# A change to a kernel

A Trainium2 kernel in raw Bass. Each change is traced through the code before it is run; then its result is given, and at the end why.

## The inputs

From the reference program:

~~~python
kernel_name = 'mk_gnn_ffn_d1_gnn_r8_0d09bc'
_drawn_inputs = setup_inputs
def setup_inputs(seed: int=0):
    np.random.seed(seed)
    _w = jnp.asarray
    def _rec_inputs():
        import jax
        import jax.numpy as jnp
        _gk = jax.random.key(seed)
        x = -0.000125 + 0.9999 * jax.random.normal(jax.random.fold_in(_gk, 1), (8192, 512), jnp.float32)
        src = jax.random.randint(jax.random.fold_in(_gk, 2), (131072,), 0, 8192, jnp.int32)
        dst = jax.random.randint(jax.random.fold_in(_gk, 3), (131072,), 0, 8192, jnp.int32)
        _o = jnp.argsort(dst, stable=True)
        src = src[_o]
        dst = dst[_o]
        edge_weight = jax.random.uniform(jax.random.fold_in(_gk, 12), (131072,), jnp.float32, 0.0, 0.999998)
        return (x, src, dst, edge_weight)
    x, src, dst, edge_weight = _rec_inputs()
    def _L0_gnn_setup():
        import jax, jax.numpy as jnp
        import numpy as np
        N_NODES = 8192
        N_EDGES = 65536
        FEAT_DIM = 512
        EMBED_DIM = 512
        key = jax.random.key(seed)
        k1, k2, k3, k4, k5 = jax.random.split(key, 5)
        x = jax.random.normal(k1, (N_NODES, FEAT_DIM), dtype=jnp.float32)
        limit = float(np.sqrt(6.0 / (EMBED_DIM + FEAT_DIM)))
        weight = jax.random.uniform(k2, (EMBED_DIM, FEAT_DIM), dtype=jnp.float32, minval=-limit, maxval=limit)
        row = jax.random.randint(k3, (N_EDGES,), 0, N_NODES, dtype=jnp.int64)
        col = jax.random.randint(k4, (N_EDGES,), 0, N_NODES, dtype=jnp.int64)
        vals = jax.random.uniform(k5, (N_EDGES,), dtype=jnp.float32)
        return {'x': x, 'weight': weight, 'row': row, 'col': col, 'vals': vals}
    _L0_gnn_all = _L0_gnn_setup()
    _L0_gnn_in = {k: v for k, v in _L0_gnn_all.items() if k in ('weight',)}
    del _L0_gnn_all
    def _L0_ffn_setup():
        import jax, jax.numpy as jnp
        import numpy as np
        MARK_AX = 0
        OP_MUL = 1
        OPCODE_BASE = 2
        ALU_LO, ALU_HI = (64, 80)
        AX_CARRY_LO, AX_CARRY_HI = (96, 112)
        OUTPUT_LO, OUTPUT_HI = (128, 144)
        NIB_A, NIB_B, RESULT, OP_START = (0, 1, 2, 3)
        GE_DIM = 160
        N_POS = 8
        N_LAYERS = 7
        OPCODE = 27
        def _decode_nibble(x16):
            return jnp.argmax(x16 > 0.5, axis=-1).astype(x16.dtype)
        key = jax.random.key(seed)
        k1, k2, k3 = jax.random.split(key, 3)
        x_bd = jax.random.uniform(k1, (4, 1024, 512), dtype=jnp.float32)
        W = jax.random.normal(k2, (N_LAYERS, GE_DIM, GE_DIM), dtype=jnp.float32) * 0.05
        b = jax.random.normal(k3, (N_LAYERS, GE_DIM), dtype=jnp.float32) * 0.01
        return {'x_bd': x_bd, 'W': W, 'b': b}
    _L0_ffn_all = _L0_ffn_setup()
    _L0_ffn_in = {k: v for k, v in _L0_ffn_all.items() if k in ('W', 'b')}
    del _L0_ffn_all
    return {'x': x, 'src': src, 'dst': dst, 'edge_weight': edge_weight, 'L0_gnn_weight': _L0_gnn_in['weight'], 'L0_ffn_W': _L0_ffn_in['W'], 'L0_ffn_b': _L0_ffn_in['b']}
def setup_inputs(seed=0):
    import zlib
    import numpy as np
    out = dict(_drawn_inputs(seed))
    spreads = {}
    factors = {}
    for name, (base, spread) in spreads.items():
        noise = np.random.default_rng([zlib.crc32(name.encode()), seed]).standard_normal(out[name].shape)
        drawn = base * np.exp(spread * noise) if base else spread * noise
        out[name] = jnp.asarray(drawn.astype(out[name].dtype))
    for name, factor in factors.items():
        out[name] = (out[name] * factor).astype(out[name].dtype)
    return out
~~~

## The kernel

This version passes the check below. Parts that the changes do not touch are left out, as marked.

~~~python
from contextlib import ExitStack
import concourse.bass as bass
from concourse import mybir
F32 = mybir.dt.float32
I32 = mybir.dt.int32
I16 = mybir.dt.int16
U16 = mybir.dt.uint16
BF16 = mybir.dt.bfloat16
ALU = mybir.AluOpType
ACT = mybir.ActivationFunctionType
AX_X = mybir.AxisListType.X
def gnn_ffn(nc, x, src, dst, edge_weight, gnn_w, ffn_w, ffn_b, out):
    P = 128
    N, D = x.shape
    E = src.shape[0]
    T = N // P
    KD = D // P
    HALVES = 2
    NC = E // (P * HALVES)
    NS = NC + T - 1
    NSP = NC + T
    AHEAD = 8
    CH = HALVES * NC
    KEY = 13
    QB = (NC * P).bit_length() - 1
    RING = 8
    SR = 8
    AGG = 4
    BEHIND = 2
    TURN_SLOTS = 6
    FFN_AT = 16
    LOADS = 16
    LT = T // LOADS
    L, G = ffn_w.shape[0], ffn_w.shape[1]
    GH = G // 2
    GP = 96
    LH = L - 2
    NT = 4
    QUARTERS = 4
    QT = T // QUARTERS
    SLOTS = QT * P
    GROUPS = QT // NT
    NH = 8
    FIRST_PACK = 2
    GS = 216
    PASSES = -(-SLOTS // GS)
    MARK_AX, OP_MUL, OPVAL = 0, 1, 2 + 27
    IN_A, IN_B, IN_OP, RESULT = 0, 1, 3 + 27, 2
    NIB0, OUT0 = 64, 128
    EPS = 1e-5
    MAGIC = float(3 << 22)
    assert N == 1 << KEY and 1 << QB == NC * P and NC == D and T == 64
    def sort_slots():
        yield "pack", 0, 0
        for k in range(1, QB + 1):
            if k > 7:
                yield "turn", k, 0
                for _ in range(TURN_SLOTS):
                    yield "rest", k, 0
                yield "turned", k, 0
            yield "flip", k, 0
            for j in reversed(range(min(k, 7) if k <= 7 else 7, k) if k > 7 else range(k)):
                yield "keys", k, j
                yield "weights", k, j
            if 7 < k < QB:
                yield "turn", k, 1
                for _ in range(TURN_SLOTS):
                    yield "rest", k, 1
                yield "turned", k, 1
                for j in reversed(range(7)):
                    yield "keys", k, j
                    yield "weights", k, j
        yield "index", 0, 0
        yield "source", 0, 0
        for what in ("maxima", "counts", "rows"):
            yield what + " summed", 0, 0
            for _ in range(TURN_SLOTS):
                yield "rest", 0, 0
            yield what, 0, 0
    TURNS = 2 * (QB - 7) - 1
    assert sum(what == "turn" for what, _, _ in sort_slots()) == TURNS
    def tile_after_turn():
        at, tiles = -8.0, []
        for what, k, _ in sort_slots():
            at += {"pack": 2.0, "flip": 0.4, "keys": 1.1, "weights": 0.9, "turned": 4.0}.get(what, 0.0)
            if what == "turn":
                tiles.append(min(T - 1, max(0, int(at / 4.4))))
        return tiles
    TURN_TILE = tile_after_turn()
    ctx = ExitStack()
    with ctx:
        def sb(name, shape, dt=F32):
            return ctx.enter_context(nc.sbuf_tensor(name, shape, dt))
        def sem(name):
            return ctx.enter_context(nc.semaphore(name))
        h_dram = nc.dram_tensor("h_rows", [N, D], F32, kind="Internal").ap()
        x1 = sb("x1", [P, T, D])
        EARLY = 2 * LH * 2 * GP + 4 * GP + 4 * 2 * GS
        AT_S = RING * D
        AT_EARLY = AT_S + SR * P
        AT_IOTA = AT_EARLY + EARLY
        AT_DATA = AT_IOTA + N // 2
        AT_SORT = AT_DATA + HALVES * 3 * NC
        AT_TAB = AT_SORT + 3 * NC + NC // 2
        REGION = AT_TAB + NSP + (NC + T) // 2
        region = sb("region", [P, REGION])
        def carver(start, end):
            at = [start]
            def carve(n, dt=F32):
                at[0] += n
                assert at[0] <= end, (at[0], end)
                v = region[:, at[0] - n:at[0]]
                return v if dt == F32 else v.bitcast(dt)
            return carve
        carve = carver(0, AT_IOTA)
        w_load = carve(KD * D).rearrange("p (k f) -> p k f", k=KD)
        wT = carve(KD * D).rearrange("p (k f) -> p k f", k=KD)
        xT = carve(2 * D).rearrange("p (s k n) -> p s k n", s=2, k=KD)
        h_out = carve(4 * D).rearrange("p (s f) -> p s f", s=4)
        junk = carve(D).bitcast(BF16).rearrange("p (s f) -> p s f", s=2)
        gathered = region[:, 0:AT_S].rearrange("p (s f) -> p s f", s=RING)
        spread = region[:, AT_S:AT_EARLY].rearrange("p (s n) -> p s n", s=SR)
        carve = carver(AT_EARLY, AT_IOTA)
        all_fwT = carve(2 * LH * 2 * GP)[0:GP, :]
        fwT = all_fwT.rearrange("p (h l e) -> p h l e", h=2, l=LH)
        all_fw_in = carve(4 * GP)[0:GP, :]
        fw_in = all_fw_in.rearrange("p (s e) -> p s e", s=2)
        act_f = carve(4 * 2 * GS)[0:GP, :].rearrange("p (b h n) -> p b h n", b=2, h=2)
        fw_load = act_f.rearrange("p b h n -> p (b h n)")[0:GH, 0:2 * LH * G].rearrange("p (h l d) -> p h l d", h=2, l=LH)
        iota_n = region[:, AT_IOTA:AT_DATA].bitcast(I16)
        carve = carver(AT_DATA, AT_SORT)
        dst_i = [carve(NC, I32) for _ in range(HALVES)]
        src_f = [carve(NC) for _ in range(HALVES)]
        weight = [carve(NC) for _ in range(HALVES)]
        carve = carver(AT_SORT, AT_TAB)
        keys = [carve(NC), carve(NC)]
        rest = carve(NC + NC // 2)
        swaps = [rest[:, i * NC // 2:(i + 1) * NC // 2].bitcast(I32) for i in range(2)]
# ... lines 139 to 166 left out
        carve = carver(AT_IOTA, AT_DATA)
        wide = max(SLOTS + P, PASSES * GS)
        both = carve(wide)
        packed = both[0:GP, :]
# ... lines 171 to 181 left out
        before = sb("before", [P, P])
# ... lines 183 to 204 left out
        psum = ctx.enter_context(nc.psum_tensor("psum", [P, 8 * D], F32))
        def bank(i, n=1):
            return psum[:, i * D:(i + n) * D]
        XT_BANK, LOW_BANK, COUNT_BANK, KEY_BANK, WEIGHT_BANK = 4, 4, 5, 6, 7
        s_w = sem("w_loaded")
        s_edge = [[sem(f"{what}_loaded{g}") for what in ("src", "dst", "weight")] for g in range(HALVES)]
        s_x = [sem(f"x_loaded{i}") for i in range(LOADS)]
        s_const = sem("constants")
        s_v = sem("vector_steps")
# ... lines 214 to 224 left out
        s_mean = sem("x_means_known")
        s_sd, s_rstd = sem("x_deviations"), sem("x_deviations_inverted")
        s_tr, s_tev, s_mm, s_hev = sem("x_transposed"), sem("xT_ready"), sem("multiplied"), sem("h_evacuated")
        s_hst = [sem(f"h_stored{u}") for u in range(4)]
# ... lines 229 to 262 left out
        def counters(eng, *names):
            found = [ctx.enter_context(eng.register(name)) for name in names]
            for register in found:
                eng.reg_mov(register, 0)
            return found
        def at_least(eng, semaphore, value):
            if not (isinstance(value, int) and value == 0):
                eng.wait_ge(semaphore, value)
        def row_of(g):
            return slice(32 * g, 32 * g + 1)
        def placed(eng, walk, g, i):
            first_t, last_t = max(0, i - NC + 1), min(T - 1, i)
            k = 2 * (i % AHEAD)
            return (eng.snap(walk[k], min_val=g * T + 1 + first_t, max_val=g * T + 1 + last_t),
                    eng.snap(walk[k + 1], min_val=g * NC + 1 + i - last_t, max_val=g * NC + 1 + i - first_t))
        SORT_STEPS = {"pack": 2, "flip": 1, "keys": 3, "weights": 3}
        def progress(turn):
            steps = turns = buffer = 0
            for what, _, _ in sort_slots():
                if what == "turn":
                    if turns == turn:
                        break
                    turns += 1
                steps += SORT_STEPS.get(what, 0)
                buffer ^= what == "weights"
            return steps, buffer
        def normalise(eng, h):
            t = slice(h * QT, (h + 1) * QT)
            def wide(a, n):
                return a[:, t].unsqueeze(2).to_broadcast([P, QT, n])
            eng.tensor_tensor(nib, x1[:, t, NIB0:NIB0 + 64], wide(all_mean, 64), ALU.subtract)
            eng.tensor_tensor(picks[:, :, 0:2], x1[:, t, MARK_AX:MARK_AX + 2], wide(all_mean, 2), ALU.subtract)
            eng.tensor_tensor(picks[:, :, 2:3], x1[:, t, OPVAL:OPVAL + 1], wide(all_mean, 1), ALU.subtract
                              ).then_inc(s_norm, 1)
            eng.wait_ge(s_norm, 2 * h + 1)
            eng.tensor_tensor(picks, picks, wide(all_rstd, 3), ALU.mult)
            eng.tensor_tensor(nib, nib, wide(all_rstd, 64), ALU.mult).then_inc(s_norm, 1)
        @block.sync
        def _(sp):
            def load_edges(g):
                for to, given, done_by in zip((src_f[g].bitcast(I32), dst_i[g], weight[g]), (src, dst, edge_weight), s_edge[g]):
                    sp.dma_start(to, given.rearrange("(g p t) -> g p t", g=HALVES, p=P)[g]).then_inc(done_by, 16)
            def load_x(i):
                n = T // LOADS
                sp.dma_start(x1[:, i * n:(i + 1) * n, :],
                             x[i * n * P:(i + 1) * n * P, :].rearrange("(t p) f -> p t f", p=P)).then_inc(s_x[i], 16)
            load_edges(0)
            sp.dma_start(w_load, gnn_w.rearrange("(k p) f -> p k f", p=P)).then_inc(s_w, 16)
            for i in range(LOADS):
                load_x(i)
            load_edges(1)
# ... lines 314 to 316 left out
            def load_ffn():
                sp.wait_ge(s_fz, 4)
                for h in range(2):
                    sp.dma_start(fw_load[:, h, :, :], ffn_w[1:L - 1, h * GH:(h + 1) * GH, :].rearrange("l e d -> e l d")
                                 ).then_inc(s_fw, 16)
                with nc.allow_non_contiguous_dma(reason="columns of the first layer, and the biases: a few hundred words"):
                    for r, s, c in ((0, 0, IN_A), (2, 0, IN_B), (4, 0, IN_OP), (1, 1, IN_A), (3, 1, IN_B), (4, 1, IN_OP)):
                        for h in range(2):
# ... lines 325 to 333 left out
            def landed(c):
                sp.wait_ge(s_gat[c % RING], 16 * (c // RING + 1))
                sp.sem_inc(s_landed, 1)
            def free(c):
                g, i = divmod(c, NC)
                if i == 0:
                    sp.wait_ge(s_tab, g + 1)
                if i % AHEAD == 0:
                    sp.reg_load(ends, chunk_end[row_of(g), i:i + AHEAD])
                sp.wait_ge(s_done, ends[i % AHEAD])
                sp.sem_inc(s_free, 1)
# ... lines 345 to 352 left out
            def store_hots(h):
                for k in range(h * (QT // NH), (h + 1) * (QT // NH)):
                    t = slice(k * NH, (k + 1) * NH)
                    sp.wait_ge(s_hot, k + 1)
                    sp.dma_start(out_v[:, t, 0:late], x1[:, t, 0:late]).then_inc(s_out, 16)
# ... lines 358 to 366 left out
        def _(pool):
# ... lines 368 to 382 left out
            for c in range(CH):
# ... lines 384 to 388 left out
                pool.indirect_dma_start(
                    gathered[:, (c + 1) % RING, :], None, h_dram,
                    bass.IndirectOffsetOnAxis(ap=dst_i[g][:, i:i + 1], axis=0),
                ).then_inc(s_gat[c % RING], 16)
# ... lines 393 to 400 left out
        def _(act):
# ... lines 402 to 404 left out
            def row_sum(a, func, bias, into):
                if sums[0] > 1:
                    act.wait_ge(s_sum, sums[0] - 1)
                act.activation(junk[:, sums[0] % 2, :], a, func, bias=bias, accum_out=into).then_inc(s_sum, 1)
                sums[0] += 1
            for k in range(KD):
                row_sum(w_load[:, k, :], ACT.Copy, 0.0, w_sum[:, k:k + 1])
            act.wait_ge(s_sum, sums[0])
            act.activation(w_sum[:, KD:2 * KD], w_sum[:, 0:KD], ACT.Copy, scale=-1.0 / D).then_inc(s_wmean, 1)
            act.wait_ge(s_wmean, 1)
            for k in range(KD):
                act.activation(w_load[:, k, :], w_load[:, k, :], ACT.Identity, bias=w_sum[:, KD + k:KD + k + 1]
                               ).then_inc(s_wc, 1)
            def x_sums(n):
                act.wait_ge(s_x[n // LT], 16)
                row_sum(x1[:, n, :], ACT.Copy, 0.0, x_sum[:, n:n + 1])
            def x_means(b):
                act.wait_ge(s_sum, sums[0])
                act.activation(x_neg[:, b * LT:(b + 1) * LT], x_sum[:, b * LT:(b + 1) * LT], ACT.Copy, scale=-1.0 / D
                               ).then_inc(s_mean, 1)
                act.wait_ge(s_mean, b + 1)
            def x_squares(n):
                row_sum(x1[:, n, :], ACT.Square, x_neg[:, n:n + 1], x_sq[:, n:n + 1])
            def x_deviations(b):
                act.wait_ge(s_sum, sums[0])
                act.activation(x_sd[:, b * LT:(b + 1) * LT], x_sq[:, b * LT:(b + 1) * LT], ACT.Sqrt, bias=eps[:, 0:1],
                               scale=1.0 / D).then_inc(s_sd, 1)
            def w_out(k):
                act.wait_ge(s_wtr, k + 1)
                act.activation(wT[:, k, :], bank(k), ACT.Copy).then_inc(s_wev, 1)
            def xT_out(n):
                act.wait_ge(s_tr, n + 1)
                if n >= 2:
                    act.wait_ge(s_mm, n - 1)
                act.activation(xT[:, n % 2, :, :].rearrange("p k n -> p (k n)"), bank(XT_BANK + n % 2), ACT.Copy
                               ).then_inc(s_tev, 1)
            def h_rows_out(n):
                act.wait_ge(s_mm, n + 1)
                if n % LT == 0:
                    act.wait_ge(s_rstd, n // LT + 1)
                if n >= 4:
                    act.wait_ge(s_hst[n % 4], 16 * (n // 4))
                act.activation(h_out[:, n % 4, :], bank(n % 4), ACT.Copy, scale=x_rstd[:, n:n + 1]).then_inc(s_hev, 1)
            def turn_out(turn):
                buffer = progress(turn)[1]
                act.wait_ge(s_turn_k[0], turn + 1)
                act.activation(keys[buffer], bank(KEY_BANK), ACT.Copy).then_inc(s_key_in[0], 1)
                act.wait_ge(s_turn_w[0], turn + 1)
                act.activation(weight[0], bank(WEIGHT_BANK), ACT.Copy).then_inc(s_wgt_in[0], 1)
            act.wait_ge(s_v, 1)
            for n in range(LT):
                x_sums(n)
            for k in range(KD):
                w_out(k)
            x_means(0)
            for n in range(LT):
                x_squares(n)
            x_deviations(0)
            for n in range(LT, 2 * LT):
                x_sums(n)
            x_means(1)
            for n in range(T):
                xT_out(n)
                if n:
                    h_rows_out(n - 1)
                    for turn in range(TURNS):
                        if TURN_TILE[turn] == n - 1:
                            turn_out(turn)
                if n + LT < T:
                    x_squares(n + LT)
                if n + 2 * LT < T:
                    x_sums(n + 2 * LT)
                if n % LT == LT - 1:
                    if n + LT < T:
                        x_deviations(n // LT + 1)
                    if n + 2 * LT < T:
                        x_means(n // LT + 2)
            h_rows_out(T - 1)
            for turn in range(TURNS):
                if TURN_TILE[turn] == T - 1:
                    turn_out(turn)
            def seed(u):
                if u >= AGG:
                    act.wait_ge(s_agg, u - AGG + 1)
                act.activation(bank((u + 1) % AGG), x1[:, u % T, :], ACT.Copy).then_inc(s_seed, 1)
            ends = counters(act, *[f"tile_end{k}" for k in range(AHEAD)])
            act.wait_ge(s_hev, T)
            for u in range(AGG):
                seed(u)
            for u in range(HALVES * T):
                g, n = divmod(u, T)
                if n == 0:
                    act.wait_ge(s_tab, g + 1)
                if n % AHEAD == 0:
                    act.reg_load(ends, tile_end[row_of(g), n:n + AHEAD])
                act.wait_ge(s_const, 7)
                act.wait_ge(s_done, ends[n % AHEAD])
                if g < HALVES - 1:
                    act.activation(x1[:, n, :], bank((u + 1) % AGG), ACT.Copy).then_inc(s_agg, 1)
                else:
                    act.activation(x1[:, n, :], bank((u + 1) % AGG), ACT.Copy, accum_out=all_sum[:, n:n + 1]).then_inc(s_agg, 1)
                if u + AGG < HALVES * T:
                    seed(u + AGG)
                if g == HALVES - 1:
                    act.wait_ge(s_agg, u + 1)
                    if n:
                        act.wait_ge(s_ev, 2 * n)
                    act.activation(neg_mean[:, :], all_sum[:, n:n + 1], ACT.Copy, scale=-1.0 / D).then_inc(s_ev, 1)
                    act.wait_ge(s_ev, 2 * n + 1)
                    act.activation(bank(LOW_BANK), x1[:, n, :], ACT.Square, bias=neg_mean[:, 0:1],
                                   accum_out=all_sq[:, n:n + 1]).then_inc(s_ev, 1)
            act.wait_ge(s_ev, 2 * T)
            go, = counters(act, "act_live")
            act.activation(all_sd[:, :], all_sq[:, :], ACT.Sqrt, bias=eps[:, 0:1], scale=1.0 / D).then_inc(s_alldev, 1)
            act.wait_ge(s_fwt, 1)
            for l in range(LH):
                for h in range(2):
                    last = act.activation(fwT[0:GH, h, l, :].rearrange("p (s e) -> p s e", s=2)[:, :, 0:GH],
                                          psum[0:GH, l * D + h * G:l * D + (h + 1) * G].rearrange("p (s e) -> p s e", s=2),
                                          ACT.Copy)
                last.then_inc(s_fwe, 1)
            act.wait_ge(s_fb, 16 * 5)
            base = [ctx.enter_context(act.register(f"abase{i}")) for i in range(NT)]
            layers, single = counters(act, "layers_wanted", "act_alone")
            def pack_tiles(h, g):
                act.wait_ge(s_place, h + 1)
                act.reg_load(base, starts[0:1, h, g * NT:(g + 1) * NT])
                act.wait_ge(s_pk, h * GROUPS + g + 1)
                for i in range(NT):
                    b = act.snap(base[i], min_val=0, max_val=SLOTS)
                    at_least(act, s_pke, h * QT + g * NT + i)
                    act.activation(packed[0:5, bass.ds(b, P)], bank(5 + 2 * (g % 2))[0:5, i * P:(i + 1) * P], ACT.Copy
                                   ).then_inc(s_pke, 1)
            def layers_of_pass(between):
                for l in range(L - 1):
                    act.reg_add(layers, layers, 1)
                    for e in range(2):
                        act.wait_ge(s_fs[e], layers)
                        act.activation(act_f[:, l % 2, e, :], bank(2 * (l % 2) + e)[0:GP, 0:2 * GS], ACT.Relu,
                                       bias=bias[:, e, l:l + 1]).then_inc(s_fa[e], 1)
                    if l in between:
                        with act.If_ne(single, 0):
                            pack_tiles(*between[l])
# ... lines 548 to 563 left out
        def _(dve):
            steps = [0]
            def step(ins):
                steps[0] += 1
                ins.then_inc(s_v, 1)
                dve.wait_ge(s_v, steps[0])
            step(dve.memset(eps[:, :], EPS))
            dve.wait_ge(s_const, 2)
            dve.tensor_copy(part_f[:, :], part_i[:, :])
            step(dve.tensor_scalar(odd_i[:, :], part_i[:, :], 1, None, ALU.bitwise_and))
            step(dve.tensor_scalar(odd_sign[:, 1:2], odd_i[:, :], 2.0, -1.0, ALU.mult, ALU.add))
            step(dve.tensor_scalar(odd_sign[:, 0:1], odd_sign[:, 1:2], -1.0, None, ALU.mult))
            def sort_edges(g):
                done = turns = now = half = 0
                def pairs(a, j):
                    v = a.rearrange("p (b s d) -> p b s d", s=2, d=1 << (j if j < 7 else j - 7))
                    return v[:, :, 0, :], v[:, :, 1, :]
                def single(a, j):
                    return a.rearrange("p (b d) -> p b d", d=1 << (j if j < 7 else j - 7))
                for what, k, j in sort_slots():
                    if what == "pack":
                        dve.wait_ge(s_edge[g][0], 16)
                        dve.tensor_scalar(keys[1].bitcast(I32), src_f[g].bitcast(I32), KEY, 0x3C000000,
                                          ALU.logical_shift_left, ALU.bitwise_or).then_inc(s_sort[g], 1)
                        dve.wait_ge(s_edge[g][1], 16)
                        dve.wait_ge(s_sort[g], 1)
                        dve.tensor_tensor(keys[0].bitcast(I32), keys[1].bitcast(I32), dst_i[g], ALU.bitwise_or
                                          ).then_inc(s_sort[g], 1)
                        dve.wait_ge(s_edge[g][2], 16)
                        done += 2
                    elif what == "flip":
                        a = keys[now]
                        dve.wait_ge(s_sort[g], done)
                        if k == 1:
                            v = a.rearrange("p (b q) -> p b q", q=4)[:, :, 2:4]
                            dve.tensor_scalar(v, v, -1.0, None, ALU.mult).then_inc(s_sort[g], 1)
                        elif k < 7:
                            u = 1 << (k - 1)
                            v = a.rearrange("p (b q) -> p b q", q=4 * u)[:, :, u:3 * u]
                            dve.tensor_scalar(v, v, -1.0, None, ALU.mult).then_inc(s_sort[g], 1)
                        elif k == 7:
                            v = a.rearrange("p (b s q) -> p b s q", s=2, q=64)
                            dve.tensor_scalar(v[:, :, 0, :], v[:, :, 0, :], odd_sign[:, 0:1], None, ALU.mult)
                            dve.tensor_scalar(v[:, :, 1, :], v[:, :, 1, :], odd_sign[:, 1:2], None, ALU.mult
                                              ).then_inc(s_sort[g], 1)
                        else:
                            u = 1 << (k - 8)
                            v = a.rearrange("p (b q) -> p b q", q=min(4 * u, NC))[:, :, u:min(3 * u, NC)]
                            dve.tensor_scalar(v, v, -1.0, None, ALU.mult).then_inc(s_sort[g], 1)
                        done += 1
                        dve.wait_ge(s_sort[g], done)
                    elif what == "keys":
                        low, high = pairs(keys[now], j)
                        to_low, to_high = pairs(keys[1 - now], j)
                        low_w, high_w = pairs(weight[g], j)
                        swap = single(swaps[half], j)
# ... lines 620 to 626 left out
                        dve.wait_ge(s_sort[g], done + 1)
                        dve.tensor_tensor(to_low, low, high, ALU.min).then_inc(s_sort[g], 1)
                        done += 3
                    elif what == "weights":
                        dve.wait_ge(s_sort[g], done - 1)
                        dve.copy_predicated(low_w, swap, high_w).then_inc(s_sort[g], 1)
                        dve.wait_ge(s_sort[g], done)
                        dve.tensor_tensor(to_high, low, high, ALU.max).then_inc(s_sort[g], 1)
                        dve.wait_ge(s_sort[g], done + 1)
                        dve.copy_predicated(high_w, swap, kept).then_inc(s_sort[g], 1)
                        done += 3
                        now = 1 - now
                        half = 1 - half
                    elif what == "turned":
                        turns += 1
                        if g == 0:
                            dve.wait_ge(s_key_in[g], turns)
                        else:
                            dve.wait_ge(s_turn_k[g], turns)
                            dve.tensor_copy(keys[now], bank(KEY_BANK)).then_inc(s_key_in[g], 1)
                            dve.wait_ge(s_turn_w[g], turns)
                            dve.tensor_copy(weight[g], bank(WEIGHT_BANK)).then_inc(s_wgt_in[g], 1)
                            dve.wait_ge(s_key_in[g], turns)
                    elif what == "index":
                        dve.wait_ge(s_sort[g], done)
                        dve.tensor_scalar(dst_i[g], keys[now].bitcast(I32), N - 1, None, ALU.bitwise_and
                                          ).then_inc(s_index, 1)
                    elif what == "source":
                        src_i = keys[1 - now].bitcast(I32)
                        step(dve.tensor_scalar(src_i, keys[now].bitcast(I32), KEY, N - 1,
                                               ALU.logical_shift_right, ALU.bitwise_and))
                        dve.tensor_copy(src_f[g], src_i).then_inc(s_fin[g], 1)
                    elif what == "maxima":
                        dve.wait_ge(s_stair[g], 1)
                        step(dve.tensor_reduce(top_f[:, :], bank(KEY_BANK).rearrange("p (b n) -> p b n", n=P), AX_X, ALU.max))
                        step(dve.tensor_scalar(top_i[:, :], top_f[:, :].bitcast(I32), KEY + 7, T - 1,
                                               ALU.logical_shift_right, ALU.bitwise_and))
                        step(dve.tensor_copy(top_f[:, :], top_i[:, :]))
                        dve.tensor_tensor(below.rearrange("p (b t) -> p b t", t=T),
                                          iota_p[:, 0:T].unsqueeze(1).to_broadcast([P, NC // P, T]),
                                          top_f[:, :].unsqueeze(2).to_broadcast([P, NC // P, T]), ALU.is_ge
                                          ).then_inc(s_fin[g], 1)
                    elif what == "counts":
                        dve.wait_ge(s_const, 7)
                        dve.wait_ge(s_stair[g], 2)
                        step(dve.tensor_scalar(m_col[:, :], bank(COUNT_BANK)[0:T, T:T + 1], float(NC - 1), None, ALU.min))
                        step(dve.tensor_tensor(last_col[:, :], m_col[:, :], part_f[0:T, :], ALU.add))
                        dve.scalar_tensor_tensor(tile_end[row_of(g), :], bank(COUNT_BANK)[row_of(g), 0:T], float(NC - 1),
                                                 iota_n[row_of(g), g * NS + 1:g * NS + 1 + T], ALU.min, ALU.add)
                        dve.tensor_scalar(over, iota_n[0:T, 0:NSP], last_col[:, 0:1], None, ALU.is_gt)
                        dve.tensor_scalar(keys[1 - now][0:T, :], iota_n[0:T, 0:NC], m_col[:, 0:1], None, ALU.is_ge
                                          ).then_inc(s_fin[g], 1)
                    elif what == "rows":
                        dve.wait_ge(s_stair[g], 3)
                        r = row_of(g)
                        to_1 = g * NC + 1
                        for cols, summed in ((slice(0, NC), bank(KEY_BANK)[r, :]), (slice(NC, NSP), bank(COUNT_BANK)[r, 0:T])):
                            dve.tensor_scalar(stair[r, cols, 0], summed, float(g * T + 1), None, ALU.add)
                            dve.scalar_tensor_tensor(stair[r, cols, 1], summed, -1.0,
                                                     iota_n[r, to_1 + cols.start:to_1 + cols.stop], ALU.mult, ALU.add)
                        dve.scalar_tensor_tensor(chunk_end[r, :], bank(WEIGHT_BANK)[r, :], float(g * NS + 1),
                                                 iota_n[r, 0:NC], ALU.add, ALU.add).then_inc(s_tab, 1)
                        dve.wait_ge(s_tab, g + 1)
                    yield what
            inverted = [0]
            def invert(b):
                dve.wait_ge(s_sd, b + 1)
                dve.reciprocal(x_rstd[:, b * LT:(b + 1) * LT], x_sd[:, b * LT:(b + 1) * LT]).then_inc(s_rstd, 1)
                inverted[0] += 1
            turns_seen = 0
            for what in sort_edges(0):
                if what == "turn":
                    while inverted[0] < LOADS and (inverted[0] * LT <= TURN_TILE[turns_seen] + 1):
                        invert(inverted[0])
                    turns_seen += 1
            while inverted[0] < LOADS:
                invert(inverted[0])
            walk = counters(dve, *[f"dve_stair{k}" for k in range(2 * AHEAD)])
            def build(g, i):
                if i % AHEAD == 0:
                    dve.reg_load(walk, stair[row_of(g), i:i + AHEAD, :].rearrange("p i w -> p (i w)"))
                tile, chunk = placed(dve, walk, g, i)
                slot = g * NS + i
                if slot >= SR:
                    dve.wait_ge(s_done, slot + 1 - SR)
                dve.scalar_tensor_tensor(spread[:, slot % SR, :], iota_n[:, bass.ds((tile - (g * T + 1)) * P, P)],
                                         src_f[g][:, bass.ds(chunk - (g * NC + 1), 1)],
                                         weight[g][:, bass.ds(chunk - (g * NC + 1), 1)].to_broadcast([P, P]),
                                         ALU.is_equal, ALU.mult).then_inc(s_op, 1)
            second = sort_edges(1)
            for i in range(NS):
                build(0, i)
                next(second, None)
                if i == SR:
                    for u in range(4):
                        dve.wait_ge(s_hst[u], 16 * (T // 4))
                    for cleared in (all_fwT, all_fw_in, bias.rearrange("p h l -> p (h l)"), fw_out[:, :]):
                        dve.memset(cleared, 0.0).then_inc(s_fz, 1)
            for _ in second:
                pass
            for i in range(NS):
                build(1, i)
            go, = counters(dve, "dve_live")
            dve.wait_ge(s_ev, 2 * T)
            for cleared in (packed, answer):
                dve.memset(cleared, 0.0)
            dve.memset(zero_row[:, :], 0.0)
            dve.memset(upto[:, :], 0.0).then_inc(s_rese, 1)
            dve.memset(ones_b[:, :], 1.0).then_inc(s_x1, 1)
            dve.wait_ge(s_x1, 1)
            seq = [0]
            def done(ins):
                seq[0] += 1
                ins.then_inc(s_seq, 1)
                dve.wait_ge(s_seq, seq[0])
            dve.wait_ge(s_alldev, 1)
            dve.tensor_scalar(all_mean[:, :], all_sum[:, :], 1.0 / D, None, ALU.mult)
            dve.reciprocal(all_rstd[:, :], all_sd[:, :]).then_inc(s_ev, 1)
            dve.wait_ge(s_ev, 2 * T + 1)
            dve.tensor_scalar(gain[:, :], all_rstd[:, :], 1.0, None, ALU.add).then_inc(s_gain, 1)
            dve.scalar_tensor_tensor(shift[:, :], all_mean[:, :], -1.0, all_rstd[:, :], ALU.mult, ALU.mult
                                     ).then_inc(s_gain, 1)
            dve.wait_ge(s_gain, 2)
            feature_steps, = counters(dve, "feature_steps_wanted")
            def again(ins):
                ins.then_inc(s_ln, 1)
                dve.reg_add(feature_steps, feature_steps, 1)
                dve.wait_ge(s_ln, feature_steps)
            def find_features(h):
                t = slice(h * QT, (h + 1) * QT)
                dve.wait_ge(s_norm, 2 * h + 2)
                dve.tensor_scalar(mark_axis, picks[:, :, 0:1], 0.5, None, ALU.is_ge)
                done(dve.scalar_tensor_tensor(nib, nib, 0.5, rev[:, :].unsqueeze(1).to_broadcast([P, QT, 64]),
                                              ALU.is_gt, ALU.mult))
                dve.scalar_tensor_tensor(marked[:, t].unsqueeze(2), picks[:, :, 1:2], 0.5, mark_axis, ALU.is_ge, ALU.mult)
                dve.tensor_copy(f_in[:, t, 4:5], picks[:, :, 2:3])
                done(dve.tensor_reduce(f_top, nib.rearrange("p t (g j) -> p t g j", g=4), AX_X, ALU.max))
                done(dve.tensor_scalar(f_val, f_top, -1.0, 16.0, ALU.mult, ALU.add))
                dve.scalar_tensor_tensor(f_in[:, t, 0:4], f_top, 0.0, f_val, ALU.is_gt, ALU.mult).then_inc(s_mark, 1)
                dve.wait_ge(s_mark, h + 1)
            def place_quarter(h):
                t = slice(h * QT, (h + 1) * QT)
                dve.wait_ge(s_rank2, h + 1)
                done(dve.scalar_tensor_tensor(place[:, t], bank(7)[:, 0:QT], 1.0, marked[:, t], ALU.add, ALU.mult))
                done(dve.tensor_scalar(place[:, t], place[:, t], -1.0, None, ALU.add))
                done(dve.tensor_tensor_scan(upto[:, 1:QT + 1], bank(7)[0:1, QT:2 * QT], zero_row[:, :], 0.0, ALU.add, ALU.add))
                done(dve.tensor_copy(starts[:, h, 0:QT + 1], upto[:, :]))
                done(dve.tensor_scalar(filled[:, :], upto[:, QT:QT + 1], 1.0 / GS, None, ALU.mult))
                dve.tensor_scalar(alone[:, h:h + 1], filled[:, :], 1.0, None, ALU.is_le)
                dve.tensor_scalar(active[:, h, :], iota_p[0:1, 0:PASSES], filled[:, 0:1], None, ALU.is_lt
                                  ).then_inc(s_place, 1)
                dve.wait_ge(s_place, h + 1)
            def slot_hots(h):
                at_least(dve, s_pk, h * GROUPS)
                for g in range(GROUPS):
                    t = slice(h * QT + g * NT, h * QT + (g + 1) * NT)
                    dve.tensor_tensor(slot_hot[:, g * NT:(g + 1) * NT, :],
                                      iota_p[:, :].unsqueeze(1).to_broadcast([P, NT, P]),
                                      place[:, t].unsqueeze(2).to_broadcast([P, NT, P]), ALU.is_equal
                                      ).then_inc(s_hotf, 1)
            pass_no, = counters(dve, "results_wanted")
            def answers(h):
                def one_pass(slots):
                    dve.reg_add(pass_no, pass_no, 1)
                    dve.wait_ge(s_res, pass_no)
                    again(dve.tensor_scalar(f_res[:, 0, :], bank(4)[0:1, 0:2 * GS], b_out[:, 0:1], MAGIC, ALU.add, ALU.add))
                    again(dve.tensor_scalar(f_res[:, 1, :], f_res[:, 0, :], MAGIC, 0.0, ALU.subtract, ALU.max))
                    again(dve.tensor_scalar(f_res[:, 0, :], f_res[:, 1, :], 15.0, None, ALU.min))
                    again(dve.scalar_tensor_tensor(answer[:, slots], f_res[:, 0, GS:2 * GS], 16.0,
                                                   f_res[:, 0, 0:GS], ALU.mult, ALU.add))
                    dve.memset(f_res[:, 1, 0:1], 0.0).then_inc(s_rese, 1)
# ... lines 798 to 805 left out
            def add_hots(h):
                for half in range(QT // NH):
# ... lines 808 to 818 left out
                    done(dve.tensor_copy(f_both_i[:, 0, :], f_both[:, :]))
                    dve.tensor_scalar(f_both_i[:, 1, :], f_both_i[:, 0, :], 15, None, ALU.bitwise_and)
                    dve.tensor_scalar(f_twice[:, :], marked[:, t], 2.0, None, ALU.mult)
                    done(dve.tensor_scalar(f_both_i[:, 2, :], f_both_i[:, 0, :], 4, None, ALU.arith_shift_right))
                    done(dve.tensor_copy(f_pair.rearrange("p t s -> p s t"), f_both_i[:, 1:3, :]))
                    done(dve.tensor_tensor(hot.rearrange("p t s j -> p (t s) j"),
# ... lines 825 to 849 left out
        def _(pe):
# ... lines 851 to 856 left out
            def turn_x(n):
                if n % LT == 0:
                    pe.wait_ge(s_x[n // LT], 16)
                if n >= 2:
                    pe.wait_ge(s_tev, n - 1)
                for k in range(KD):
                    last = pe.transpose(bank(XT_BANK + n % 2)[:, k * P:(k + 1) * P], x1[:, n, k * P:(k + 1) * P], ident[:, :])
                last.then_inc(s_tr, 1)
            def multiply(n):
                pe.wait_ge(s_tev, n + 1)
                if n < 4:
                    pe.wait_ge(s_wev, KD)
                else:
                    pe.wait_ge(s_hev, n - 3)
                for k in range(KD):
                    last = pe.matmul(bank(n % 4), xT[:, n % 2, k, :], wT[:, k, :], start=(k == 0), stop=(k == KD - 1))
                last.then_inc(s_mm, 1)
            def turn_edges(g, turn):
                steps, buffer = progress(turn)
                pe.wait_ge(s_sort[g], steps - 1)
                if turn or g:
                    pe.wait_ge(s_key_in[g if turn else g - 1], turn if turn else TURNS)
                for b in range(NC // P):
                    last = pe.transpose(bank(KEY_BANK)[:, b * P:(b + 1) * P], keys[buffer][:, b * P:(b + 1) * P], ident[:, :])
                last.then_inc(s_turn_k[g], 1)
                pe.wait_ge(s_sort[g], steps)
                if turn or g:
                    pe.wait_ge(s_wgt_in[g if turn else g - 1], turn if turn else TURNS)
                for b in range(NC // P):
                    last = pe.transpose(bank(WEIGHT_BANK)[:, b * P:(b + 1) * P], weight[g][:, b * P:(b + 1) * P], ident[:, :])
                last.then_inc(s_turn_w[g], 1)
            def turn_maxima(g):
                steps, buffer = progress(TURNS)
                pe.wait_ge(s_sort[g], steps)
                for b in range(NC // P):
                    last = pe.transpose(bank(KEY_BANK)[:, b * P:(b + 1) * P], keys[buffer][:, b * P:(b + 1) * P], ident[:, :])
                last.then_inc(s_stair[g], 1)
            def sum_counts(g):
                pe.wait_ge(s_fin[g], 2)
                blocks = NC // P
                for b in range(blocks):
                    pe.matmul(bank(COUNT_BANK)[0:T, 0:T], ones[:, 0:T], below[:, b * T:(b + 1) * T],
                              start=(b == 0), stop=(b == blocks - 1))
                for b in range(blocks):
                    last = pe.matmul(bank(COUNT_BANK)[0:T, T:T + 1], below[:, b * T:(b + 1) * T], ones[:, 0:1],
                                     start=(b == 0), stop=(b == blocks - 1))
                last.then_inc(s_stair[g], 1)
            def sum_rows(g):
                buffer = progress(TURNS)[1]
                pe.wait_ge(s_fin[g], 3)
                pe.matmul(bank(KEY_BANK)[0:T, :], ones[0:T, 0:T], over[:, 0:NC], start=True, stop=True)
                pe.matmul(bank(COUNT_BANK)[0:T, 0:T], ones[0:T, 0:T], over[:, NC:NSP], start=True, stop=True)
                pe.matmul(bank(WEIGHT_BANK)[0:T, :], ones[0:T - 1, 0:T], keys[1 - buffer][0:T - 1, :],
                          start=True, stop=True).then_inc(s_stair[g], 1)
            turn_x(0)
            for n in range(T):
                if n + 1 < T:
                    turn_x(n + 1)
                multiply(n)
                for turn in range(TURNS):
                    if TURN_TILE[turn] == n:
                        turn_edges(0, turn)
            turn_maxima(0)
            sum_counts(0)
            sum_rows(0)
            walk = counters(pe, *[f"pe_stair{k}" for k in range(2 * AHEAD)])
            def add_step(g, i):
                if i == 0:
                    pe.wait_ge(s_tab, g + 1)
                if i % AHEAD == 0:
                    pe.reg_load(walk, stair[row_of(g), i:i + AHEAD, :].rearrange("p i w -> p (i w)"))
                tile, chunk = placed(pe, walk, g, i)
                slot = g * NS + i
                pe.wait_ge(s_op, slot + 1)
                pe.wait_ge(s_landed, walk[2 * (i % AHEAD) + 1])
                pe.wait_ge(s_seed, walk[2 * (i % AHEAD)])
                pe.matmul(psum[:, bass.ds(tile % AGG * D, D)], spread[:, slot % SR, :],
                          region[:, bass.ds(chunk % RING * D, D)],
                          start=False, stop=True, skip_group_check=True).then_inc(s_done, 1)
            turns = 0
            second = sort_slots()
            for i in range(NS):
                add_step(0, i)
                what = next(second, ("", 0, 0))[0]
                if what == "turn":
                    turn_edges(1, turns)
                    turns += 1
# ... lines 944 to 947 left out
                elif what == "rows summed":
                    sum_rows(1)
            assert turns == TURNS and next(second, None) is None
            for i in range(NS):
                add_step(1, i)
# ... lines 953 to 966 left out
            def rank_quarter(h):
                t = slice(h * QT, (h + 1) * QT)
                pe.wait_ge(s_mark, h + 1)
                if h:
                    pe.wait_ge(s_place, h)
                pe.matmul(bank(7)[:, 0:QT], before[:, :], marked[:, t], start=True, stop=True)
                pe.matmul(bank(7)[:, QT:2 * QT], ones[:, :], marked[:, t], start=True, stop=True).then_inc(s_rank2, 1)
            def pack_tiles(h, g):
                k = h * GROUPS + g
                pe.wait_ge(s_hotf, k + 1)
                if k >= 2:
                    pe.wait_ge(s_pke, (k - 1) * NT)
                for i in range(NT):
                    last = pe.matmul(bank(5 + 2 * (g % 2))[0:5, i * P:(i + 1) * P], f_in[:, k * NT + i, :],
                                     slot_hot[:, g * NT + i, :], start=True, stop=True)
                last.then_inc(s_pk, 1)
            def spread_tiles(h, g):
                pe.wait_ge(s_quarter, h + 1)
                pe.reg_load(base, starts[0:1, h, g * NT:(g + 1) * NT])
                at_least(pe, s_spe, h * GROUPS + g)
                for i in range(NT):
                    b = pe.snap(base[i], min_val=0, max_val=SLOTS)
                    last = pe.matmul(bank(6)[:, i * P:(i + 1) * P], ones_b[:, :], answer[:, bass.ds(b, P)],
                                     start=True, stop=True)
                last.then_inc(s_sp, 1)
# ... lines 992 to 1026 left out
                def between(l):
                    if l == 0 and h + 1 < QUARTERS:
                        rank_quarter(h + 1)
                    if h and 0 <= l - FIRST_PACK < GROUPS:
                        spread_tiles(h - 1, l - FIRST_PACK)
                    if h + 1 < QUARTERS and 0 <= l - FIRST_PACK < GROUPS:
                        with pe.If_ne(single, 0):
                            pack_tiles(h + 1, l - FIRST_PACK)
# ... lines 1035 to 1046 left out
_INS = ["x", "src", "dst", "edge_weight", "L0_gnn_weight", "L0_ffn_W", "L0_ffn_b"]
def kernel(**inputs):
# ... lines 1049 to 1054 left out
    for name in _INS:
        a = _np.ascontiguousarray(inputs[name])
        arrays[f"in_{name}"] = a
        args.append(nc.dram_tensor(f"in_{name}", a.shape, _mybir.dt.from_np(a.dtype), kind="ExternalInput").ap())
    args.append(nc.dram_tensor("out_0", inputs["x"].shape, _mybir.dt.float32, kind="ExternalOutput").ap())
# ... lines 1060 to 1063 left out
~~~

## The check

Each version is built for the chip and then run in the instruction-level simulator with its race detector on. The run must end, and the outputs must be finite and agree with the reference within bounds. A version can fail by a data race, a semaphore race, a deadlock, NaN or inf, wrong values, a read of memory that it has not written, or a refusal by the build. The simulator fills memory that was never written with NaN and refuses most reads of bytes that still belong to an earlier tile.

## Change 1, to the kernel above

~~~diff
--- before.py
+++ after.py
@@ -79,14 +79,23 @@
             yield what, 0, 0
     TURNS = 2 * (QB - 7) - 1
     assert sum(what == "turn" for what, _, _ in sort_slots()) == TURNS
-    def tile_after_turn():
-        at, tiles = -8.0, []
-        for what, k, _ in sort_slots():
-            at += {"pack": 2.0, "flip": 0.4, "keys": 1.1, "weights": 0.9, "turned": 4.0}.get(what, 0.0)
+    def plan():
+        pack, flip, key_step, weight_step, turn, turned, tile = 9.0, 0.4, 1.05, 1.0, 1.3, 2.7, 3.75
+        vector, tensor, n, behind, inverts, b = 3.0, 24.0, 0, [], [], 0
+        for what, _, _ in sort_slots():
+            vector += {"pack": pack, "flip": flip, "keys": key_step, "weights": weight_step}.get(what, 0.0)
             if what == "turn":
-                tiles.append(min(T - 1, max(0, int(at / 4.4))))
-        return tiles
-    TURN_TILE = tile_after_turn()
+                while n < T - 1 and tensor + tile / 2 < vector:
+                    tensor, n = tensor + tile, n + 1
+                behind.append(n)
+                vector = tensor = max(vector, tensor)
+                vector, tensor = vector + turned, tensor + turn
+            inverts.append(0)
+            while b < LOADS and (vector > 24.0 + (b * LT + 1) * tile or what == "turn" and b <= n // LT):
+                inverts[-1], b = inverts[-1] + 1, b + 1
+        inverts[-1] += LOADS - b
+        return behind, inverts
+    TURN_TILE, INVERTS = plan()
     ctx = ExitStack()
     with ctx:
         def sb(name, shape, dt=F32):
@@ -451,34 +460,36 @@
                 act.activation(keys[buffer], bank(KEY_BANK), ACT.Copy).then_inc(s_key_in[0], 1)
                 act.wait_ge(s_turn_w[0], turn + 1)
                 act.activation(weight[0], bank(WEIGHT_BANK), ACT.Copy).then_inc(s_wgt_in[0], 1)
+            def statistics():
+                for b in range(LOADS):
+                    for n in range(b * LT, (b + 1) * LT):
+                        x_sums(n)
+                        yield
+                    x_means(b)
+                    yield
+                    for n in range(b * LT, (b + 1) * LT):
+                        x_squares(n)
+                        yield
+                    x_deviations(b)
+                    yield
+            known = statistics()
+            def some_statistics(units):
+                for _ in range(units):
+                    next(known, None)
             act.wait_ge(s_v, 1)
-            for n in range(LT):
-                x_sums(n)
             for k in range(KD):
                 w_out(k)
-            x_means(0)
-            for n in range(LT):
-                x_squares(n)
-            x_deviations(0)
-            for n in range(LT, 2 * LT):
-                x_sums(n)
-            x_means(1)
+            some_statistics(LT)
+            xT_out(0)
+            some_statistics(LT + 2)
             for n in range(T):
-                xT_out(n)
                 if n:
+                    xT_out(n)
                     h_rows_out(n - 1)
                     for turn in range(TURNS):
                         if TURN_TILE[turn] == n - 1:
                             turn_out(turn)
-                if n + LT < T:
-                    x_squares(n + LT)
-                if n + 2 * LT < T:
-                    x_sums(n + 2 * LT)
-                if n % LT == LT - 1:
-                    if n + LT < T:
-                        x_deviations(n // LT + 1)
-                    if n + 2 * LT < T:
-                        x_means(n // LT + 2)
+                some_statistics(3)
             h_rows_out(T - 1)
             for turn in range(TURNS):
                 if TURN_TILE[turn] == T - 1:
@@ -693,14 +704,9 @@
                 dve.wait_ge(s_sd, b + 1)
                 dve.reciprocal(x_rstd[:, b * LT:(b + 1) * LT], x_sd[:, b * LT:(b + 1) * LT]).then_inc(s_rstd, 1)
                 inverted[0] += 1
-            turns_seen = 0
-            for what in sort_edges(0):
-                if what == "turn":
-                    while inverted[0] < LOADS and (inverted[0] * LT <= TURN_TILE[turns_seen] + 1):
-                        invert(inverted[0])
-                    turns_seen += 1
-            while inverted[0] < LOADS:
-                invert(inverted[0])
+            for what, ready in zip(sort_edges(0), INVERTS):
+                for _ in range(ready):
+                    invert(inverted[0])
             walk = counters(dve, *[f"dve_stair{k}" for k in range(2 * AHEAD)])
             def build(g, i):
                 if i % AHEAD == 0:
~~~

### Trace

1. Hunks in order.
   - Hunk 1: `tile_after_turn` becomes `plan()`. It gives `TURN_TILE` (the tile after which PE and ACT serve each sort turn) and the new `INVERTS` (reciprocals per sort slot).
   - Hunk 2, ACT queue: `statistics()` is a generator over `x_sum`, `x_neg`, `x_sq`, `x_sd`, `junk`, with `s_sum`, `s_mean`, `s_sd`. `w_out` moves before the first x sums, `xT_out(0)` leaves the loop, and three units run per tile.
   - Hunk 3, DVE queue: `invert` is placed by `zip(sort_edges(0), INVERTS)`. It touches `x_sd`, `x_rstd`, `s_sd`, `s_rstd`.

2. Sizes: T=64, KD=4, LT=4, LOADS=16, NC=131072/256=512, QB=16, TURNS=17. `plan` uses LT, LOADS and T, all set above it. Its six-way unpacking has six values.

3. `plan()` by hand.
   - Before the first turn, vector = 3+9+7·0.4+28·2.05 = 72.2. The loop `tensor + tile / 2 < vector` from 24 runs 13 times, so n=13 and tensor=72.75. Then vector=75.45 and tensor=74.05.
   - k=8 adds 0.4+2.05, giving 77.9, so n=14. Seven pairs (14.35) follow: vector 94.95, tensor 79.2, four steps, n=18.
   - Continuing the same way: 20, 24, 26, 30, 33, 37, 40, 44, 48, 52, 56, 60, then 63 by the cap, and 63 again for k=16.
   - The list is 13, 14, 18, 20, 24, 26, 30, 33, 37, 40, 44, 48, 52, 56, 60, 63, 63. That is 17 entries, non-decreasing, all at most 63, so every turn is emitted on PE and ACT once and in order.

4. Can two turns on one tile jam? Turns 15 and 16 are both at 63. PE issues `turn_edges(0, 15)` and then `turn_edges(0, 16)`; the second waits `s_key_in[0]` at 16. ACT, after `h_rows_out(T - 1)`, issues `turn_out(15)` and then 16. The DVE stages between them wait on neither queue's later work. The chain PE, ACT, DVE, PE, ACT advances.

5. Unit count of `statistics()`. Each block has 4 sums, 1 mean, 4 squares and 1 deviation: 10 units, 160 in all. Before the loop, `some_statistics(LT)` and `some_statistics(LT + 2)` give 4+6=10, so `x_deviations(0)` is issued. When iteration n starts, 10+3n units are out; after n=49 the total is 10+150=160. Later `next(known, None)` calls do nothing. Nothing is left over.

6. Does each statistic still follow its input? `x_means(b)` opens with `act.wait_ge(s_sum, sums[0])` and ends with `act.wait_ge(s_mean, b + 1)`, so `x_squares` reads a finished `x_neg`. `x_deviations(b)` waits for `s_sum` at the full count. `x_sums(n)` keeps the `s_x[n // LT]` wait, and squares of that block come after it. Blocks now come strictly in order, so `s_mean` and `s_sd` count block numbers exactly. `eps` is covered by the retained `act.wait_ge(s_v, 1)`.

7. `junk` alternates on `sums[0] % 2`, behind `act.wait_ge(s_sum, sums[0] - 1)`, so a slot's previous writer has completed. The region is later reused by gathers; the final `x_deviations(15)` at n=49 drains `s_sum` completely before the last h rows.

8. Reordered start on ACT: `w_out(0..3)` wait for `s_wtr`. The PE lines producing it (851 to 856) are left out; the ACT work printed ahead of them, the `s_wc` increments, is unmoved and still precedes `w_out`. Nothing printed makes the weight transposes need the x sums. `turn_x(0)` is followed by `xT_out(0)`, waiting `s_tr` at 1. Inside the loop, `if n:` guards `xT_out(n)`, so tile 0 is not evacuated twice and `s_tev` ends at 64.

9. Could ACT wait for a reciprocal whose deviation it has yet to issue? `h_rows_out(4b)` waits `s_rstd` at b+1 in iteration 4b+1, where 10+3(4b+1)=12b+13 units are out. `x_deviations(b)` is unit 10b+10. First trip: 13 against 10; b=7: 97 against 80; b=15: all 160 are out. Always covered.

10. Could DVE block on `turned` while ACT still needs a later `invert`? `turn_out(t)` runs after `h_rows_out(TURN_TILE[t])`, which needs blocks up to `TURN_TILE[t] // 4`. `plan` takes `what == "turn" and b <= n // LT`, inclusive, at the turn slot, and DVE runs these inverts before it resumes the generator into `turned`. With n=13, blocks 0 to 3 are inverted; n=33 needs block 8, given at the turn with n=30; n=60 needs 15, whose threshold 252.75 was passed at n=56. Holds.

11. The opposite cycle: `invert(b)` is placed too early, DVE waits for `s_sd`, and ACT sits in a `turn_out` that needs DVE past that invert. For next turn tile m, ACT has issued 10+3(m+1) units before that `turn_out`, so the need is 10b ≤ 3m+3.
    - The time threshold is vector > 27.75+15b. Before turn 0 (72.2) it admits b=0, 1, 2: 20 ≤ 42.
    - b=3 comes at turn 0 (75.45), next m=14: 30 ≤ 45.
    - b=4: next m=18, 40 ≤ 57. b=6: m=24, 60 ≤ 75. b=8: at the turn with n=30, next m=33, 80 ≤ 102.
    - b=10: at the turn with n=37 (179.4), next m=40, 100 ≤ 123. b=13: m=52, 130 ≤ 159. b=15: m at least 56, 150 ≤ 171.
    - Every case has slack. PE blocked in `turn_edges` at m has already issued `turn_x(m + 1)`, so ACT's `xT_out(m + 1)` is not held.

12. ACT held in an ordinary `h_rows_out(n)` while DVE waits at `invert(b')`: if b' ≤ n//4, step 9 says its deviation is out; if b' is larger, block n//4 has already been inverted. No cycle.

13. `zip` alignment: `sort_edges` is partly left out, but it prints one `yield what` per item of `sort_slots()`, and `plan` appends one entry per item. `zip` asks the generator first, so it is run to exhaustion. `inverts[-1] += LOADS - b` adds 0, and the total is 16.

14. Races: DVE writes `x_rstd` in disjoint block columns and reads `x_sd` after `s_sd`. ACT reads `x_rstd` behind `s_rstd`. The Trainium skill says that VectorE and ScalarE queues are strict FIFO but that same-engine read-after-write needs a wait; the new neighbours share no operands without the waits of step 6. Reciprocals between sort steps touch no sort buffer. PSUM banks 4 to 7 keep their guards: `turn_edges` waits `s_key_in` and `s_wgt_in`, and `xT_out` waits `s_mm`.

15. Weighing: arithmetic, values and operands are unchanged; only order moves. The riskiest new piece is the early `invert` against `turn_out`, closed by 10b ≤ 3m+3 over the computed list and by `b <= n // LT`. The left-out consumers of these semaphores remain the only residue. The forecast is that it passes.

Verdict before the run: it passes the check (chance of passing: 93 in 100).

### Result

The version passed the check. It also gave the right result on a Trainium2 chip.

## Why change 1 passed

A near version deadlocked:

~~~text
DeadlockException: Deadlock detected!
simulate(): machine quiescent with 5 timeline(s) still parked — deadlock:
  Core 0: DVE waits for ACT, ACT waits for DVE.
  The program has branches, so an instruction said to be still to come may never run.
  Core 0: DVE is stuck at I-12528 (EventSemaphore, just before kernel.py:623): keys_turned0 (Sem131) is 0 and must be >= 1. ACT I-8911 (Activation, kernel.py:460) would add 1, but comes 11 instructions after I-8894, where ACT is stuck; 16 more instructions would add to it.
[cut]
~~~

From that version to this one:

~~~diff
--- before.py
+++ after.py
@@ -92,5 +92,5 @@
                 vector, tensor = vector + turned, tensor + turn
             inverts.append(0)
-            while b < LOADS and vector > 24.0 + (b * LT + 2) * tile:
+            while b < LOADS and (vector > 24.0 + (b * LT + 1) * tile or what == "turn" and b <= n // LT):
                 inverts[-1], b = inverts[-1] + 1, b + 1
         inverts[-1] += LOADS - b
~~~

The tightest place is the first turn. `plan()` brings `vector` to 72.2 there, puts the turn on tile 13, and leaves `vector` at 75.45 after the pause. ACT reaches `turn_out(0)` only after `h_rows_out(13)`, and `h_rows_out(12)` waits for `s_rstd` at 4, so `invert(3)` must precede DVE's `turned` wait.

The new condition grants b=3 in the turn's own slot, on either clause: 75.45 exceeds 24+13·3.75=72.75, and `what == "turn" and b <= n // LT` gives 3 <= 3. The `turned` slot comes later in the generator.

The near version asked for `vector > 24.0 + (b * LT + 2) * tile`, 76.5 for b=3. It therefore left `invert(3)` behind the `turned` wait. That fits the message: DVE waits for `keys_turned0` at 1, which ACT I-8911 would raise, while ACT is stuck earlier at I-8894 waiting for DVE. The message is cut before naming ACT's semaphore; likely it is `s_rstd` at `h_rows_out(12)`.

The opposite cycle, an invert too early, is excluded by 10b <= 3m+3 at every turn. The deciding rule comes from the code: each engine runs its waits in program order, so a reciprocal that ACT needs before a turn must precede DVE's wait on that turn.

The trace in hindsight. The forecast was right, and step 10 decided it: inverts granted in the turn slot run before DVE resumes into `turned`. The near version fails in exactly that way. Step 11 closes the reverse cycle. Recounted: the 17 turn tiles, the 160 units, 12b+13 against 10b+10, and the slack at each listed b all hold. No conclusion of the trace is false, but two details are. Step 7 says that gathers reuse the region after `junk`: by the carvers `junk` is columns 7168 to 7680 of `region`, past `gathered`, which ends at 4096, and `all_fw_in` and `act_f` reuse it. Step 14 counts the `s_mm` wait of `xT_out` as a guard of PSUM: it guards the two SBUF slots of `xT`, while banks 4 and 5 are guarded by `s_tr` in `xT_out` and `s_tev` in `turn_x`. Step 8 rested on left-out PE lines and step 13 on partly left-out `sort_edges`; the passing run settles both for the simulator, and the right result on the chip agrees.

To carry over. When a plan computed at build time places one engine's work among waits on another, check at each such wait that everything the other engine needs before answering was issued earlier, and that none was issued before its own producer can run. Compute the list at the tightest point, here the first turn.
